# A change to a kernel

A Trainium2 kernel in raw Bass. Each change is traced through the code before it is run; then its result is given, and at the end why.

## The inputs

The reference program's inputs, by name, type and shape:

~~~text
r_item_emb_d128: float32 [2048, 128]
r_item_id: int32 [2048]
r_likes_level: int32 [2048]
r_views_level: int32 [2048]
r_item_seq: int32 [2048, 50]
L0_rec_item_table: float32 [91718, 128]
L0_rec_cate_table: float32 [11, 128]
L0_rec_mm_w: float32 [128, 128]
L0_rec_mm_b: float32 [128]
L0_rec_mm_ln_g: float32 [128]
L0_rec_mm_ln_b: float32 [128]
L0_rec_aw1: float32 [512, 64]
L0_rec_ab1: float32 [64]
L0_rec_aw2: float32 [64, 1]
L0_rec_ab2: float32 [1]
L0_rec_se_w1: float32 [5, 2]
L0_rec_se_b1: float32 [2]
L0_rec_se_w2: float32 [2, 5]
L0_rec_se_b2: float32 [5]
L0_rec_bil_W: float32 [4, 128, 128]
L0_rec_cross_K: float32 [2, 1920, 1920]
L0_rec_cross_bias: float32 [2, 1920]
L0_rec_w1: float32 [1920, 512]
L0_rec_b1: float32 [512]
L0_rec_ln1g: float32 [512]
L0_rec_ln1b: float32 [512]
L0_rec_w2: float32 [512, 256]
L0_rec_b2: float32 [256]
L0_rec_ln2g: float32 [256]
L0_rec_ln2b: float32 [256]
L0_rec_w3: float32 [256, 1]
L0_rec_b3: float32 [1]
~~~

## The kernel

This version passes the check below. Parts that the changes do not touch are left out, as marked.

~~~python
from contextlib import ExitStack
import concourse.bass as bass
from concourse import mybir
ALU = mybir.AluOpType
ACT = mybir.ActivationFunctionType
AX = mybir.AxisListType
F32 = mybir.dt.float32
F32R = mybir.dt.float32r
I32 = mybir.dt.int32
P = 128
EMB = 128
SEQ = 50
# ... lines 13 to 19 stand in the diff
NB = TPC * P
GRP = 10
SUB = 5
NG = SEQ // GRP
KG = 5
UNITS = FEATS // KG
# ... lines 26 to 31 stand in the diff
WEIGH_SPLIT = 4
LEAST = -3.0e38
MASKED = -1.0e9
DMA = 16
ROWS = {}
_at = 0
for _name, _n in (("mm_b", EMB), ("mm_g", EMB), ("mm_lb", EMB), ("ab1", HID), ("aw2", HID), ("b1", H1),
                  ("b2", H2), ("se_w1", 2 * FIELDS), ("se_b1", 2), ("se_w2", 2 * FIELDS), ("se_b2", FIELDS),
# ... lines 40 to 46 left out
for _name, _n in (("g1", 4), ("lb1", 4), ("g2", 2), ("lb2", 2), ("w3", 2), ("cb", 2 * FEATS), ("ab1t", 1), ("aw2h", 2)):
    COLS[_name] = (_at, _at + _n)
    _at += _n
NCOLS = _at
BLOCKS = 2 * FEATS * UNITS
# ... lines 52 to 72 stand in the diff
    where = []
    for j in range(TILES[0]):
        where.append([lead + NG * j + g for g in range(NG)])
    for c in range(1, CHUNKS):
        at = open_steps + STEPS * (c - 1)
# ... lines 78 to 90 stand in the diff
    for c in range(CHUNKS):
        if c:
            order.append(("r", c, FEATS - 1))
        for b in range(STREAM):
            w = c * STREAM + b
            if w + 2 < CHUNKS * STREAM:
                order.append(("w", w + 2))
            k = b - BLOCKS
            if k > 0 and c + 1 < CHUNKS:
                order.append(("r", c + 1, k - 1))
    return order
# ... lines 102 to 104 left out
def build(nc, idx_d, table_d, cate_d, embT_d, rows_d, cols_d, mmw_d, aw1_d, bil_d, kx_d, w1_d, w2_d, out_d, ntiles):
    assert sum(TILES) == ntiles
    with ExitStack() as ctx:
        def sb(name, shape, dt=F32):
            return ctx.enter_context(nc.sbuf_tensor(name, shape, dt))
        def ps(name, shape):
            return ctx.enter_context(nc.psum_tensor(name, shape, F32))
        def sem(name):
            return ctx.enter_context(nc.semaphore(name))
        dnn_d = nc.dram_tensor("dnn_scratch", (FEATS, P, ntiles, P), F32, kind="Internal").ap()
        img_d = nc.dram_tensor("img_scratch", (ntiles, P, EMB), F32, kind="Internal").ap()
# ... lines 116 to 119 left out
        tps = aps[:, 0:SUB * P]
        gps = aps[:, SUB * P:(SUB + 1) * P]
        hps = ps("hps", [P, 2 * 512])
        hsum = hps[:, 0:SUB * P]
        hscore = hps[:, SUB * P:SUB * P + GRP]
        X0h = sb("X0h", [P, FEATS, NB], F32R)
# ... lines 126 to 139 stand in the diff
        negT = sb("negT", [P, 2, P])
        keep = sb("keep", [P, 2, SEQ])
        mbias = sb("mbias", [P, 2, SEQ])
        sc = sb("sc", [P, NG, GRP])
        pw = sb("pw", [P, GRP])
        nmax = sb("nmax", [P, NG])
        corr = sb("corr", [P, NG])
        gsum = sb("gsum", [P, NG])
        rsum = sb("rsum", [P, NG])
# ... lines 149 to 153 left out
        rinv = tiny[:, 6:7]
        eps = tiny[:, 8:9]
        se2 = tiny[:, 17:19]
        z5 = tiny[:, 19:24]
# ... lines 158 to 164 stand in the diff
        frstd = sb("frstd", [P, TPC])
        se10 = sb("se10", [P, 2 * FIELDS])
        dn = sb("dn", [P, TPC * H1 // P, P])
        h1 = dn[:].rearrange("p f b -> p (f b)").rearrange("p (t n) -> p t n", t=TPC)
# ... lines 169 to 184 left out
        bil = sb("bil", [P, 4, EMB])
        w2 = sb("w2", [P, H1 // P, H2])
        aw1 = xnew[:, 0:4 * HID].rearrange("p (q n) -> p q n", q=4)
        img_rows = eT[:, 0, 0:IMG_ROWS].rearrange("p (q n) -> p q n", q=3)
        mmw = eT[:, 0, IMG_ROWS:IMG_ROWS + EMB]
# ... lines 190 to 207 left out
        img_sd_ready = sem("img_sd_ready")
        img_norm = sem("img_norm")
        img_gelu = sem("img_gelu")
        img_stored = sem("img_stored")
# ... lines 212 to 219 stand in the diff
        x_ready = sem("x_ready")
        x0_free = sem("x0_free")
        bank_free = sem("bank_free")
        mm_done = sem("mm_done")
# ... lines 224 to 227 left out
        feat_landed = [sem(f"feat_landed{i}") for i in range(SBUFS)]
        e_landed = [sem(f"e_landed{i}") for i in range(NG)]
# ... lines 230 to 237 left out
        p_ready = sem("p_ready")
        weighed = sem("weighed")
        e_free = sem("e_free")
# ... lines 241 to 248 stand in the diff
        fvar_ready = sem("fvar_ready")
        fsd_ready = sem("fsd_ready")
        tgt_ready = sem("tgt_ready")
# ... lines 252 to 265 left out
        probsT_ready = sem("probsT_ready")
        res_ready = sem("res_ready")
        out_stored = sem("out_stored")
# ... lines 269 to 275 stand in the diff
        def split_slot(w):
            return w % RING
        def span(c):
            return TILES[c] * P
        def e_sub(g, u, s):
            return e[:, g * GRP + 2 * s + u, :]
        block = ctx.enter_context(nc.Block())
        @block.sync
        def _(sp):
            sp.dma_start(idx_all[:], idx_d).then_inc(idx_in, DMA)
            sp.dma_start(dn[:].rearrange("p f b -> p (f b)"), embT_d).then_inc(img_in, DMA)
            sp.dma_start(mmw, mmw_d).then_inc(img_in, DMA)
            sp.dma_start(img_rows.rearrange("p q n -> p (q n)"), rows_d[:, 0:IMG_ROWS]).then_inc(img_in, DMA)
            sp.dma_start(rows[:], rows_d[:, IMG_ROWS:NROWS]).then_inc(consts_in, DMA)
            sp.dma_start(cols[:], cols_d).then_inc(consts_in, DMA)
# ... lines 291 to 299 stand in the diff
                    sp.dma_start(raw[:, slot, 0:width(item[1])], src).then_inc(raw_landed[slot], DMA)
                else:
                    c, k = item[1:]
                    if k == 0:
                        sp.wait_ge(dnn_stored, DMA * (BASE[c] + TILES[c] - TILES[0]))
                    src = dnn_d[k, :, BASE[c]:BASE[c] + TILES[c], :].rearrange("p t b -> p (t b)")
                    sp.dma_start(raw[:, slot, 0:span(c)], src).then_inc(raw_landed[slot], DMA)
            sp.wait_ge(res_ready, 1).then_inc(res_ready, -1)
            sp.dma_start(out_d, tgt[0:ntiles, :]).then_inc(out_stored, DMA)
            sp.wait_ge(out_stored, DMA)
        @block.gpsimd
        def _(pool):
# ... lines 312 to 321 left out
            def features(t):
                pool.wait_ge(S_free, 1).then_inc(S_free, -1)
                b = t % SBUFS
# ... lines 325 to 328 left out
            for t in range(ntiles):
                for g in range(NG):
                    if g == 2 and t + 1 < ntiles:
                        features(t + 1)
                    if t:
                        pool.wait_ge(e_free, 1).then_inc(e_free, -1)
                    for s in range(g * GRP, (g + 1) * GRP):
                        gather(e[:, s, :], table_d, t, s, e_landed[g])
        @block.tensor
        def _(pe):
            mm = nc.tensor.matmul
            def images():
                pe.wait_ge(img_in, 3 * DMA)
                for t in range(ntiles):
                    last = mm(xps[:, t // 4, (t % 4) * P:(t % 4 + 1) * P], dn[:, t, :], mmw, start=True, stop=True)
                last.then_inc(img_mm, 1)
            def transposes(t, g, u, swing=False):
                if u == 0:
                    pe.wait_ge(e_landed[g], (t + 1) * (DMA * GRP))
                pe.wait_ge(tp_free, 1).then_inc(tp_free, -1)
                for s in range(SUB):
                    last = nc.tensor.transpose(tps[:, s * P:(s + 1) * P], e_sub(g, u, s), ident[:])
                if swing:
                    pe.wait_ge(tgt_ready, 1).then_inc(tgt_ready, -1)
                    last = nc.tensor.transpose(gps, tgt[:], ident[:])
                last.then_inc(tp_ready, 1)
            def head_turn():
                pe.wait_ge(tgt_ready, 1).then_inc(tgt_ready, -1)
                pe.wait_ge(tp_free, 1).then_inc(tp_free, -1)
# ... lines 358 to 364 stand in the diff
                    if b == SUB * P:
                        last.then_inc(eT_free, 2)
                    for u in range(2):
                        last = mm(hsum[u * HID:(u + 1) * HID, a:b], A3[:], teT[:, u, a:b], start=False, stop=True)
# ... lines 369 to 374 stand in the diff
            def head_share(t):
                par = t % 2
                pe.wait_ge(tT_ready, 1).then_inc(tT_ready, -1)
                pe.wait_ge(bank4_free, 1).then_inc(bank4_free, -1)
                mm(mps[:, P:2 * P], A02[:], tT[:, par, :], start=True, stop=True)
                mm(mps[:, 2 * P:2 * P + 1], tT[:, par, :], avec[:], start=True, stop=True).then_inc(m_ready, 1)
            def tail_turn(t):
                pe.wait_ge(se_ready, 1).then_inc(se_ready, -1)
                pe.wait_ge(tp_free, 1).then_inc(tp_free, -1)
                for f in range(FIELDS):
                    last = nc.tensor.transpose(tps[:, f * P:(f + 1) * P], S[:, t % SBUFS, f, :], ident[:])
                last.then_inc(tp_ready, 1)
            def tail_bilinear():
                pe.wait_ge(seT_ready, 1).then_inc(seT_ready, -1)
                pe.wait_ge(bank4_free, 1).then_inc(bank4_free, -1)
                for i in range(4):
                    last = mm(mps[:, i * P:(i + 1) * P], bil[:, i, :], dn[:, i, :], start=True, stop=True)
                last.then_inc(m_ready, 1)
            def products(c, layer, n, kg):
                Xh, Xl = (X0h, X0l) if layer == 0 else (X1h, X1l)
                nb = span(c)
# ... lines 396 to 407 stand in the diff
                    if i == 0:
# ... lines 409 to 423 stand in the diff
                        elif k == 0:
                            pe.wait_ge(bank4_free, 1).then_inc(bank4_free, -1)
# ... lines 426 to 432 stand in the diff
                            if c + 1 < CHUNKS and k:
# ... lines 434 to 439 stand in the diff
            def fc_turn1(j, bank=FCB):
                pe.wait_ge(h1n_ready, 1).then_inc(h1n_ready, -1)
                if bank == FCB:
                    pe.wait_ge(bank4_free, 1).then_inc(bank4_free, -1)
                for k in range(H1 // P):
                    last = nc.tensor.transpose(xps[:, bank, k * P:(k + 1) * P], h1[:, j, k * P:(k + 1) * P], ident[:])
                last.then_inc(fT_ready, 1)
            def fc_w2(j, bank=FCB):
# ... lines 448 to 450 left out
                for k in range(H1 // P):
                    last = mm(xps[:, bank, 0:H2], h1_T(j)[:, k, :], w2[:, k, :], start=(k == 0), stop=(k == H1 // P - 1))
                last.then_inc(fmm_ready, 1)
            def fc_turn2(js, bank=FCB):
# ... lines 455 to 457 left out
                for k in range(H2 // P):
                    for i, j in enumerate(js):
                        at = (len(js) * k + i) * P
                        last = nc.tensor.transpose(xps[:, bank, at:at + P], h2(j)[:, k * P:(k + 1) * P], ident[:])
                last.then_inc(fT_ready, 1)
            def fc_w3(T):
                pe.wait_ge(g_ready, len(pairs(T))).then_inc(g_ready, -len(pairs(T)))
                pe.wait_ge(bank4_free, 1).then_inc(bank4_free, -1)
                for j in range(T):
                    for k in range(H2 // P):
                        last = mm(mps[:, j:j + 1], g2T([j], k)[:, 0, :], col("w3", k), start=(k == 0),
# ... lines 469 to 483 stand in the diff
                if p.share is not None:
                    head_share(p.share)
                if p.lift is not None:
                    tail_bilinear()
            def step(p):
                T, k = p.fc, p.k
                products(p.chunk, p.layer, p.n, 0)
                if T and 2 <= k < T + 2:
                    fc_turn1(k - 2)
                if T and k == T + 3:
                    fc_turn2(pairs(T)[0])
                if T > 2 and k == T + 4:
# ... lines 496 to 510 stand in the diff
                    head_turn()
                products(p.chunk, p.layer, p.n, 2)
                if T and 2 <= k < T + 2:
                    fc_w2(k - 2)
                if p.share is not None:
                    head_share(p.share)
                if p.lift is not None:
                    tail_bilinear()
            images()
            pe.wait_ge(ident_ok, 1)
            pe.wait_ge(consts_ok, 1)
            for p in opening:
                if p.lift == 0:
                    pe.wait_ge(late_in, 2 * DMA)
# ... lines 525 to 529 left out
            T = TILES[-1]
# ... lines 531 to 535 left out
            for q, js in enumerate(pairs(T)):
# ... lines 537 to 542 left out
        def _(act):
            af = nc.scalar.activation
            def done(ins):
                link(act, act_done, ins)
# ... lines 547 to 555 left out
            def head_fetch(t):
                b = t % SBUFS
                act.dma_start(S[:, b, 3, :], img_d[t]).then_inc(img_landed[b], DMA)
            def copy_eT(u, swing=None):
                act.wait_ge(tp_ready, 1).then_inc(tp_ready, -1)
                act.wait_ge(eT_free, 1).then_inc(eT_free, -1)
                if swing is not None:
# ... lines 563 to 572 left out
            def exps(g):
                act.wait_ge(sc_ready, 1).then_inc(sc_ready, -1)
                if g:
                    af(corr[:, g:g + 1], nmax[:, g - 1:g], ACT.Exp, scale=-1.0, bias=nmax[:, g:g + 1])
                done(af(pw[:], sc[:, g, :], ACT.Exp, bias=nmax[:, g:g + 1], accum_out=gsum[:, g:g + 1]))
                act.sem_inc(p_ready, 1)
            def weigh(g, part):
                for s in part:
                    x = e[:, g * GRP + s, :]
                    last = af(x, x, ACT.Copy, scale=pw[:, s:s + 1])
                if s == GRP - 1:
                    last.then_inc(weighed, 1)
            def tail_gate():
                act.wait_ge(gate_ready, 1).then_inc(gate_ready, -1)
                af(g5[:], g5[:], ACT.Exp, scale=-1.0).then_inc(gexp_ready, 1)
            def tail_copy(t):
                if 0 < t <= TILES[0]:
                    act.wait_ge(dn_free, 1).then_inc(dn_free, -1)
                elif t:
                    act.wait_ge(dnn_stored, DMA * (t - TILES[0]))
# ... lines 593 to 597 left out
            def tail_store(t):
                act.wait_ge(dn_full, 1).then_inc(dn_full, -1)
                act.dma_start(dnn_d[:, :, t, :].rearrange("f p b -> p f b"), dn[:, 0:FEATS, :]).then_inc(dnn_stored, DMA)
            def tail_hi(j):
                act.wait_ge(dn_full, 1).then_inc(dn_full, -1)
                af(X0h[:, :, j * P:(j + 1) * P], dn[:, 0:FEATS, :], ACT.Copy).then_inc(hi_done, 1)
            def w_hi(w):
                rs, n = raw_slot["w", w], width(w)
                act.wait_ge(raw_landed[rs], DMA).then_inc(raw_landed[rs], -DMA)
                if w > 1:
                    act.wait_ge(split_free, 1).then_inc(split_free, -1)
                af(Wh[:, split_slot(w), 0:n], raw[:, rs, 0:n], ACT.Copy).then_inc(hi_done, 1)
            def r_hi(c, k):
                rs = raw_slot["r", c, k]
                act.wait_ge(raw_landed[rs], DMA).then_inc(raw_landed[rs], -DMA)
                act.wait_ge(x0_free, 1).then_inc(x0_free, -1)
                af(X0h[:, k, 0:span(c)], raw[:, rs, 0:span(c)], ACT.Copy).then_inc(hi_done, 1)
            def x_hi(c, layer, n):
                act.wait_ge(xnew_ready, 1).then_inc(xnew_ready, -1)
                Xh = X1h if layer == 0 else X0h
                af(Xh[:, n, 0:span(c)], xnew[:, 0:span(c)], ACT.Copy).then_inc(xhi_done, 1)
# ... lines 619 to 621 left out
            def fc_gelu1(j, bank=FCB):
                act.wait_ge(fT_ready, 1).then_inc(fT_ready, -1)
                for k in range(H1 // P):
                    last = af(h1_T(j)[:, k, :], xps[:, bank, k * P:(k + 1) * P], ACT.Gelu, scale=col("g1", k), bias=col("lb1", k))
                done(last)
# ... lines 627 to 629 left out
            def fc_gelu2(js, bank=FCB):
                act.wait_ge(fT_ready, 1).then_inc(fT_ready, -1)
                n = len(js)
                for k in range(H2 // P):
                    last = af(g2T(js, k), xps[:, bank, n * k * P:n * (k + 1) * P].rearrange("p (t b) -> p t b", t=n),
                              ACT.Gelu, scale=col("g2", k), bias=col("lb2", k))
                done(last)
# ... lines 637 to 639 left out
            def unit(c, b):
                if c * STREAM + b + 2 < TOTAL:
                    w_hi(c * STREAM + b + 2)
            def opening_step(p):
                if p.fetch is not None:
                    head_fetch(p.fetch)
                if p.summed:
                    weigh(p.summed[1], range(WEIGH_SPLIT, GRP))
                if p.gate is not None:
                    tail_gate()
                if p.lift is not None:
                    tail_copy(p.lift)
                if p.grp:
                    copy_eT(0)
                    copy_eT(1, p.swing)
                elif p.swing is not None:
# ... lines 656 to 664 stand in the diff
                    r_hi(c, FEATS - 1)
                unit(c, 3 * k)
                if p.fetch is not None:
# ... lines 668 to 675 stand in the diff
                    tail_copy(p.lift)
                if p.grp:
                    copy_eT(0)
                unit(c, 3 * k + 1)
# ... lines 680 to 685 left out
                if p.pair is not None:
                    tail_store(p.pair)
                if p.grp:
                    copy_eT(1, p.swing)
# ... lines 690 to 702 stand in the diff
                    if k == 0:
                        x_hi(c, 1, FEATS - 1)
                    if c + 1 < CHUNKS and k:
                        r_hi(c + 1, k - 1)
            act.sem_inc(S_free, SBUFS)
# ... lines 708 to 720 left out
            T = TILES[-1]
# ... lines 722 to 725 left out
            for q, js in enumerate(pairs(T)):
# ... lines 727 to 730 left out
        def _(dve):
            v = nc.vector
            def done(ins):
                link(dve, dve_done, ins)
            def images():
                dve.wait_ge(img_mm, 1).then_inc(img_mm, -1)
                psum = xps[:].rearrange("p k n -> p (k n)").rearrange("p (t n) -> p t n", n=EMB)
                def wide(q):
                    return img_rows[:, q:q + 1, :].to_broadcast([P, ntiles, EMB])
                done(v.tensor_tensor(dn[:], psum, wide(0), ALU.add))
                for t in range(ntiles):
                    last = v.bn_stats(img_stats[:, t, :], dn[:, t, :])
                done(last)
                for t in range(ntiles):
                    last = v.bn_aggr(img_mv[:, t, :], img_stats[:, t, :])
                last.then_inc(img_var, 1)
                dve.wait_ge(img_sd_ready, 1).then_inc(img_sd_ready, -1)
                done(v.reciprocal(img_sd, img_sd))
                for t in range(ntiles):
                    last = v.tensor_scalar(dn[:, t, :], dn[:, t, :], img_mv[:, t, 0:1], img_sd[:, t:t + 1],
                                           ALU.subtract, ALU.mult)
                done(last)
                done(v.tensor_tensor(dn[:], dn[:], wide(1), ALU.mult))
                v.tensor_tensor(dn[:], dn[:], wide(2), ALU.add).then_inc(img_norm, 1)
            def head_aim(t):
                par, b = t % 2, t % SBUFS
                dve.wait_ge(img_landed[b], (t // SBUFS + 1) * DMA)
                dve.wait_ge(feat_landed[b], (t // SBUFS + 1) * (3 * DMA))
                done(v.tensor_tensor(tgt[:], S[:, b, 2, :], S[:, b, 3, :], ALU.add))
                dve.sem_inc(tgt_ready, 1)
                done(v.tensor_scalar(keep[:, par, :], idx_all[:, t, 0:SEQ], 0.0, None, ALU.not_equal))
                done(v.tensor_scalar(mbias[:, par, :], idx_all[:, t, 0:SEQ], 0.0, MASKED, ALU.is_equal, ALU.mult))
            def head_neg(t):
                par = t % 2
                dve.wait_ge(m_ready, 1).then_inc(m_ready, -1)
                done(v.tensor_scalar(negT[:, par, :], mps[:, P:2 * P], col("ab1t", 0), -1.0, ALU.add, ALU.mult))
                done(v.tensor_scalar(cb[:, par:par + 1], mps[:, 2 * P:2 * P + 1], aconst[:], None, ALU.add))
                dve.sem_inc(bank4_free, 1)
            def times_target(t, u):
                par = t % 2
                dve.wait_ge(eT_ready, 1).then_inc(eT_ready, -1)
                v.tensor_tensor(teT[:, u, :].rearrange("p (s b) -> p s b", s=SUB), eT[:, u, :].rearrange("p (s b) -> p s b", s=SUB),
                                tT[:, par:par + 1, :].to_broadcast([P, SUB, P]), ALU.mult).then_inc(te_ready, 1)
# ... lines 774 to 780 stand in the diff
                k = slice(g * GRP, (g + 1) * GRP)
# ... lines 782 to 788 stand in the diff
                v.tensor_scalar(nmax[:, g:g + 1], gmax[:], -1.0, before, ALU.mult, ALU.min).then_inc(sc_ready, 1)
            def softmax_sum(g):
                dve.wait_ge(p_ready, 1).then_inc(p_ready, -1)
                if g == 0:
                    done(v.tensor_copy(rsum[:, 0:1], gsum[:, 0:1]))
                else:
                    done(v.scalar_tensor_tensor(out=rsum[:, g:g + 1], in0=rsum[:, g - 1:g], scalar=corr[:, g:g + 1],
# ... lines 796 to 811 stand in the diff
                done(v.tensor_reduce(z5[:], S[:, b, :, :], AX.X, ALU.add))
                w1v = row("se_w1").rearrange("p (j f) -> p j f", j=2)
                done(v.scalar_tensor_tensor(out=se10[:].rearrange("p (j f) -> p j f", j=2),
                                            in0=z5[:].rearrange("p (o f) -> p o f", o=1).to_broadcast([P, 2, FIELDS]),
                                            scalar=1.0 / EMB, in1=w1v, op0=ALU.mult, op1=ALU.mult))
                done(v.tensor_reduce(se2[:], se10[:].rearrange("p (j f) -> p j f", j=2), AX.X, ALU.add))
                done(v.tensor_tensor(se2[:], se2[:], row("se_b1"), ALU.add))
                done(v.tensor_scalar(se2[:], se2[:], 0.0, None, ALU.max))
                w2v = row("se_w2").rearrange("p (f j) -> p f j", j=2)
                done(v.tensor_tensor(se10[:].rearrange("p (f j) -> p f j", j=2),
                                     se2[:].rearrange("p (o j) -> p o j", o=1).to_broadcast([P, FIELDS, 2]), w2v, ALU.mult))
                done(v.tensor_reduce(g5[:], se10[:].rearrange("p (f j) -> p f j", j=2), AX.X, ALU.add))
                done(v.tensor_tensor(g5[:], g5[:], row("se_b2"), ALU.add))
                dve.sem_inc(gate_ready, 1)
            def tail_gate_apply(t):
                b = t % SBUFS
                dve.wait_ge(gexp_ready, 1).then_inc(gexp_ready, -1)
                done(v.tensor_scalar(g5[:], g5[:], 1.0, None, ALU.add))
                done(v.reciprocal(g5[:], g5[:]))
                done(v.tensor_tensor(S[:, b, :, :], S[:, b, :, :],
                                     g5[:].rearrange("p (f o) -> p f o", o=1).to_broadcast([P, FIELDS, EMB]), ALU.mult))
                dve.sem_inc(se_ready, 1)
            def tail_pairs():
                dve.wait_ge(m_ready, 1).then_inc(m_ready, -1)
                at = FIELDS
                for i in range(4):
                    n = FIELDS - 1 - i
                    v.tensor_tensor(dn[:, at:at + n, :], dn[:, i + 1:FIELDS, :],
                                    mps[:, i * P:(i + 1) * P].rearrange("p (o b) -> p o b", o=1).to_broadcast([P, n, P]),
                                    ALU.mult).then_inc(dve_done, 1)
                    at += n
# ... lines 843 to 845 left out
            def tail_lo(j):
                dve.wait_ge(hi_done, 1).then_inc(hi_done, -1)
                hi = X0h[:, :, j * P:(j + 1) * P].bitcast(F32)
                done(v.tensor_tensor(X0l[:, :, j * P:(j + 1) * P], dn[:, 0:FEATS, :], hi, ALU.subtract))
                dve.sem_inc(dn_free, 1)
# ... lines 851 to 868 stand in the diff
            def x_scale(c, layer, n):
                nb = span(c)
                dve.wait_ge(sum_done, 1).then_inc(sum_done, -1)
                dve.wait_ge(mm_done, 1).then_inc(mm_done, -1)
                v.scalar_tensor_tensor(out=xnew[:, 0:nb], in0=xps[:, n % BANKS, 0:nb], scalar=col("cb", layer * FEATS + n),
                                       in1=xnew[:, 0:nb], op0=ALU.add, op1=ALU.mult).then_inc(scaled, 1)
            def x_end(c, layer, n):
# ... lines 876 to 878 left out
                if layer == 1:
                    done(v.tensor_tensor(xnew[:, 0:nb], xnew[:, 0:nb], X1h[:, n, 0:nb].bitcast(F32), ALU.add))
                    done(v.tensor_tensor(xnew[:, 0:nb], xnew[:, 0:nb], X1l[:, n, 0:nb].bitcast(F32), ALU.add))
                dve.sem_inc(xnew_ready, 1)
            def x_lo(c, layer, n):
                nb = span(c)
                Xh, Xl = (X1h, X1l) if layer == 0 else (X0h, X0l)
                dve.wait_ge(xhi_done, 1).then_inc(xhi_done, -1)
                done(v.tensor_tensor(Xl[:, n, 0:nb], xnew[:, 0:nb], Xh[:, n, 0:nb].bitcast(F32), ALU.subtract))
                dve.sem_inc(x_ready, 1)
            def unit(c, b):
                if c * STREAM + b + 2 < TOTAL:
                    w_lo(c * STREAM + b + 2)
            def unit_out(c, b):
                if c * STREAM + b + 2 < TOTAL:
# ... lines 894 to 900 left out
            def fc_norm(j, x):
                return v.tensor_scalar(x, x, fmv[:, j, 0:1], frstd[:, j:j + 1], ALU.subtract, ALU.mult)
# ... lines 903 to 906 left out
            def fc_bias2(j, bank=FCB):
                dve.wait_ge(fmm_ready, 1).then_inc(fmm_ready, -1)
                done(v.tensor_tensor(h2(j), xps[:, bank, 0:H2], row("b2"), ALU.add))
# ... lines 910 to 917 left out
            def fc_logits(c):
                dve.wait_ge(fmm_ready, 1).then_inc(fmm_ready, -1)
                done(v.tensor_scalar(logits[:, BASE[c]:BASE[c] + TILES[c]], mps[:, 0:TILES[c]], row("b3"), None, ALU.add))
                dve.sem_inc(bank4_free, 1)
            def h1_bias(b):
                done(v.tensor_tensor(h1[:, b, :], xps[:, b, :], row("b1"), ALU.add))
                dve.sem_inc(bank_free if b < BANKS else bank4_free, 1)
            def h1_rest(c):
                dve.wait_ge(mm_done, 1).then_inc(mm_done, -1)
                for b in range(1, TILES[c]):
                    h1_bias(b)
                if TILES[c] < BANKS:
                    dve.sem_inc(bank_free, BANKS - TILES[c])
            def opening_step(p):
                if p.neg is not None:
# ... lines 933 to 944 stand in the diff
                if p.gate is not None:
                    tail_gate_apply(p.gate)
                if p.fold is not None:
                    tail_fold(p.fold)
                if p.aim is not None:
                    head_aim(p.aim)
                if p.pair is not None:
                    tail_lo(p.pair)
            def step(p):
                c, k, T = p.chunk, p.k, p.fc
                prev = (c, p.layer, p.n - 1) if p.n else (c, 0, FEATS - 1) if p.layer else None
                if c and k == 0:
                    r_lo(c, FEATS - 1)
                unit(c, 3 * k)
                if prev:
                    x_sum(c, prev[2])
                unit_out(c, 3 * k)
                if T and k == 0:
                    h1_rest(c - 1)
                if prev:
                    x_scale(*prev)
                if T and 3 <= k < T + 3:
                    fc_bias2(k - 3)
                if p.neg is not None:
                    head_neg(p.neg)
                if prev:
                    x_end(*prev)
                if T and k == T + 2:
                    fc_stats(T - 1, h2(T - 1))
# ... lines 974 to 999 stand in the diff
                    tail_fold(p.fold)
                if p.aim is not None:
                    head_aim(p.aim)
# ... lines 1003 to 1012 left out
            def w1_stage(c):
                for k in range(FEATS):
                    if k == 0:
                        x_sum(c, FEATS - 1)
                        x_scale(c, 1, FEATS - 1)
                        x_end(c, 1, FEATS - 1)
                    if k == FEATS - 1:
                        dve.wait_ge(mm_done, 1).then_inc(mm_done, -1)
                        h1_bias(0)
                    unit(c, BLOCKS + k)
                    unit_out(c, BLOCKS + k)
                    if k == 0:
# ... lines 1025 to 1034 stand in the diff
            done(v.tensor_copy(A02[:, HID:2 * HID], A02[:, 0:HID]))
            part = xnew[:, 4 * HID:5 * HID]
            done(v.tensor_tensor(part, A02[:, 0:HID], row("aw2"), ALU.mult))
            done(v.tensor_reduce(avec[:], part, AX.X, ALU.add))
            done(v.tensor_tensor(part, row("ab1"), row("aw2"), ALU.mult))
            done(v.tensor_reduce(aconst[:], part, AX.X, ALU.add))
            done(v.tensor_tensor(aconst[:], aconst[:], row("ab2"), ALU.add))
            done(v.tensor_copy(A3[:], aw1[:, 3, :]))
            done(v.tensor_tensor(A12[:], aw1[:, 1, :], aw1[:, 2, :], ALU.subtract))
            done(v.tensor_scalar(col("cb", 0, FEATS), col("cb", 0, FEATS), 1.0, None, ALU.add))
# ... lines 1045 to 1053 left out
            dve.sem_inc(x_ready, FEATS)
# ... lines 1055 to 1058 left out
            c, T = CHUNKS - 1, TILES[-1]
# ... lines 1060 to 1076 left out
            done(v.tensor_scalar(probs[:], probs[:], 1.0, None, ALU.add))
# ... lines 1078 to 1082 left out
def kernel(**inputs):
# ... lines 1084 to 1098 left out
    host = {
# ... lines 1100 to 1108 left out
        "cross_K": x["cross_K"].reshape(2, UNITS, KG, P, FEATS, P).transpose(0, 4, 1, 3, 2, 5)
                   .reshape(2 * FEATS * UNITS, P, KG * P),
# ... lines 1111 to 1123 left out
~~~

## The check

Each version is built for the chip and then run in the instruction-level simulator with its race detector on. The run must end, and the outputs must be finite and agree with the reference within bounds. A version can fail by a data race, a semaphore race, a deadlock, NaN or inf, wrong values, a read of memory that it has not written, or a refusal by the build. The simulator fills memory that was never written with NaN and refuses most reads of bytes that still belong to an earlier tile.

## Change 1, to the kernel above

~~~diff
--- before.py
+++ after.py
@@ -13,7 +13,7 @@
 HID = 64
 FIELDS = 5
 FEATS = FIELDS + FIELDS * (FIELDS - 1) // 2
-TILES = (2, 3, 4, 4, 3)
+TILES = (4, 4, 4, 4)
 CHUNKS = len(TILES)
 BASE = tuple(sum(TILES[:c]) for c in range(CHUNKS))
 TPC = max(TILES)
@@ -26,6 +26,7 @@
 H1 = 512
 H2 = 256
 RING = 3
+WRING = 5
 SBUFS = 3
 BANKS = 3
 EPS = 1e-5
@@ -52,21 +53,21 @@
 STREAM = BLOCKS + FEATS
 STEPS = 2 * FEATS
 GROUP_STEPS = {
-    4: [[1 + 6 * j + g for g in range(NG)] for j in range(4)],
-    3: [[1 + 8 * j + g + g // 3 for g in range(NG)] for j in range(3)],
-    2: [[1 + 12 * j + 2 * g for g in range(NG)] for j in range(2)],
+    4: [[6 * j + g for g in range(NG)] for j in range(4)],
+    3: [[8 * j + g + g // 3 for g in range(NG)] for j in range(3)],
+    2: [[12 * j + 2 * g for g in range(NG)] for j in range(2)],
 }
 class Step:
     def __init__(self, chunk, k):
         self.chunk, self.k = chunk, k
         self.layer, self.n = (None, None) if chunk is None else divmod(k, FEATS)
-        self.grp = self.open = self.summed = None
+        self.grp = self.open = self.rate = self.summed = None
         self.fetch = self.aim = self.swing = self.share = self.neg = None
         self.fold = self.gate = self.lift = self.pair = None
         self.fc = TILES[chunk - 1] if chunk else 0
 def make_plan():
     lead = 3
-    open_steps = lead + NG * TILES[0] + 5
+    open_steps = lead + NG * TILES[0] + 6
     plan = [Step(None, k) for k in range(open_steps)]
     for c in range(CHUNKS):
         plan += [Step(c, k) for k in range(STEPS)]
@@ -78,13 +79,13 @@
         where += [[at + k for k in ks] for ks in GROUP_STEPS[TILES[c]]]
     for t, ks in enumerate(where):
         for g, k in enumerate(ks):
-            plan[k].grp = plan[k + 1].open = plan[k + 2].summed = (t, g)
+            plan[k].grp = plan[k + 1].open = plan[k + 2].rate = plan[k + 3].summed = (t, g)
         s, last = ks[0], ks[-1]
         plan[s - 3].aim = plan[s - 2].swing = plan[s - 1].share = plan[s].neg = t
         plan[max(s - 5, 0)].fetch = t
-        plan[last + 2].fold = plan[last + 3].gate = plan[last + 4].lift = plan[last + 5].pair = t
+        plan[last + 3].fold = plan[last + 4].gate = plan[last + 5].lift = plan[last + 6].pair = t
         if t >= SBUFS:
-            assert max(s - 5, 0) > where[t - SBUFS][-1] + 4
+            assert max(s - 5, 0) > where[t - SBUFS][-1] + 5
     return plan[:open_steps], [plan[open_steps + STEPS * c:open_steps + STEPS * (c + 1)] for c in range(CHUNKS)]
 def load_order():
     order = [("w", 0), ("w", 1)]
@@ -126,14 +127,16 @@
         X0l = sb("X0l", [P, FEATS, NB], F32R)
         X1h = sb("X1h", [P, FEATS, NB], F32R)
         X1l = sb("X1l", [P, FEATS, NB], F32R)
-        raw = sb("raw", [P, RING, KG * P])
+        raw_at = -(-nc.sbuf_base // 32) * 32
+        raw = sb("raw", [P, WRING, KG * P])
+        assert nc.sbuf_base == raw_at + 4 * WRING * KG * P
+        Wl = nc.alloc_sbuf_tensor_at("Wl", [P, WRING, KG * P], F32R, offset=raw_at)
         Wh = sb("Wh", [P, RING, KG * P], F32R)
-        Wl = sb("Wl", [P, RING, KG * P], F32R)
         xnew = sb("xnew", [P, NB])
         e = sb("e", [P, NG * GRP, EMB])
         eT = sb("eT", [P, 2, SUB * P])
         teT = sb("teT", [P, 2, SUB * P])
-        hidT = teT[:, 0, :]
+        hidT = sb("hidT", [P, SUB * P])
         idx_all = sb("idx_all", [P, ntiles, SEQ + 3], I32)
         S = sb("S", [P, SBUFS, FIELDS, EMB])
         tT = sb("tT", [P, 2, P])
@@ -158,7 +161,6 @@
         g5 = tiny[:, 24:29]
         fstats = tiny[:, 29:35]
         acc = sb("acc", [P, 2, EMB])
-        hist = sb("hist", [P, EMB])
         tgt = sb("tgt", [P, EMB])
         fmv = sb("fmv", [P, TPC, 2])
         fsd = sb("fsd", [P, TPC])
@@ -212,8 +214,9 @@
         img_landed = [sem(f"img_landed{i}") for i in range(SBUFS)]
         act_done = sem("act_done")
         dve_done = sem("dve_done")
-        raw_landed = [sem(f"raw_landed{i}") for i in range(RING)]
-        raw_free = sem("raw_free")
+        raw_landed = [sem(f"raw_landed{i}") for i in range(WRING)]
+        w_free = sem("w_free")
+        r_free = sem("r_free")
         split_free = sem("split_free")
         hi_done = sem("hi_done")
         w_ready = sem("w_ready")
@@ -241,8 +244,9 @@
         sum_done = sem("sum_done")
         scaled = sem("scaled")
         hid_ready = sem("hid_ready")
-        hps_free = sem("hps_free")
+        hscore_free = sem("hscore_free")
         score_ready = sem("score_ready")
+        hist_done = sem("hist_done")
         lo_done = sem("lo_done")
         bank4_free = sem("bank4_free")
         m_ready = sem("m_ready")
@@ -269,7 +273,7 @@
         NCONST = 4
         opening, chunks = make_plan()
         order = load_order()
-        raw_slot = {item: i % RING for i, item in enumerate(order)}
+        raw_slot = {item: i % WRING for i, item in enumerate(order)}
         TOTAL = CHUNKS * STREAM
         def width(w):
             return KG * P if w % STREAM < BLOCKS else H1
@@ -291,9 +295,12 @@
             sp.dma_start(aw1, aw1_d.rearrange("(q p) n -> p q n", p=P)).then_inc(consts_in, DMA)
             sp.dma_start(bil[:], bil_d.rearrange("i d e -> d i e")).then_inc(late_in, DMA)
             sp.dma_start(w2[:], w2_d.rearrange("(k p) n -> p k n", p=P)).then_inc(late_in, DMA)
-            for item in order:
+            for i, item in enumerate(order):
                 slot = raw_slot[item]
-                sp.wait_ge(raw_free, 1).then_inc(raw_free, -1)
+                if i >= WRING and order[i - WRING][0] == "w":
+                    sp.wait_ge(w_free, 1).then_inc(w_free, -1)
+                elif i >= WRING:
+                    sp.wait_ge(r_free, 1).then_inc(r_free, -1)
                 if item[0] == "w":
                     c, b = divmod(item[1], STREAM)
                     src = kx_d[b] if b < BLOCKS else w1_d[(b - BLOCKS) * P:(b - BLOCKS + 1) * P, :]
@@ -358,7 +365,6 @@
                 nc.tensor.transpose(gps, tgt[:], ident[:]).then_inc(tp_ready, 1)
             def hidden():
                 pe.wait_ge(te_ready, 2).then_inc(te_ready, -2)
-                pe.wait_ge(hps_free, 1).then_inc(hps_free, -1)
                 for a, b in ((0, 512), (512, SUB * P)):
                     for u in range(2):
                         last = mm(hsum[u * HID:(u + 1) * HID, a:b], A12[:], eT[:, u, a:b], start=True, stop=False)
@@ -369,6 +375,7 @@
                 last.then_inc(h_ready, 1)
             def score():
                 pe.wait_ge(hid_ready, 1).then_inc(hid_ready, -1)
+                pe.wait_ge(hscore_free, 1).then_inc(hscore_free, -1)
                 for s in range(SUB):
                     last = mm(hscore[:, 2 * s:2 * s + 2], hidT[:, s * P:(s + 1) * P], col("aw2h", 0, 2), start=True, stop=True)
                 last.then_inc(score_ready, 1)
@@ -396,12 +403,14 @@
                 out = xps[:, n % BANKS, 0:nb]
                 if kg == 0:
                     pe.wait_ge(bank_free, 1).then_inc(bank_free, -1)
+                w = c * STREAM + (layer * FEATS + n) * UNITS + kg
+                low = raw_slot["w", w]
                 pe.wait_ge(w_ready, 1).then_inc(w_ready, -1)
                 for i in range(KG):
                     k = kg * KG + i
                     if n == 0:
                         pe.wait_ge(x_ready, 1).then_inc(x_ready, -1)
-                    wh, wl = Wh[:, kg, i * P:(i + 1) * P], Wl[:, kg, i * P:(i + 1) * P]
+                    wh, wl = Wh[:, kg, i * P:(i + 1) * P], Wl[:, low, i * P:(i + 1) * P]
                     m0 = mm(out, wh, Xh[:, k, 0:nb], start=(k == 0), stop=False)
                     m1 = mm(out, wh, Xl[:, k, 0:nb], start=False, stop=False)
                     m2 = mm(out, wl, Xh[:, k, 0:nb], start=False, stop=(k == FEATS - 1))
@@ -409,15 +418,18 @@
                         m0.then_inc(split_free, 1)
                         if c and layer == 0 and n == 0 and kg == 0:
                             m1.then_inc(x0_free, 1)
+                        if w:
+                            m2.then_inc(w_free, 1)
                 if kg == UNITS - 1:
                     m2.then_inc(mm_done, 1)
             def w1_products(c):
                 T = TILES[c]
+                assert T > 1
                 tiles = [b for b in (0, 1, 3, 2) if b < T]
                 for k in range(FEATS):
                     pe.wait_ge(w_ready, 1).then_inc(w_ready, -1)
                     pe.wait_ge(x_ready, 1).then_inc(x_ready, -1)
-                    s = k % RING
+                    s, low = k % RING, raw_slot["w", c * STREAM + BLOCKS + k]
                     for b in tiles:
                         if k == 0 and b < BANKS:
                             pe.wait_ge(bank_free, 1).then_inc(bank_free, -1)
@@ -426,7 +438,7 @@
                         out = xps[:, b, :]
                         xh, xl = X0h[:, k, b * P:(b + 1) * P], X0l[:, k, b * P:(b + 1) * P]
                         m0 = mm(out, xh, Wh[:, s, 0:H1], start=(k == 0), stop=False)
-                        m1 = mm(out, xh, Wl[:, s, 0:H1], start=False, stop=False)
+                        m1 = mm(out, xh, Wl[:, low, 0:H1], start=False, stop=False)
                         m2 = mm(out, xl, Wh[:, s, 0:H1], start=False, stop=(k == FEATS - 1))
                         if b == 0:
                             m0.then_inc(split_free, 1)
@@ -434,6 +446,8 @@
                                 m1.then_inc(x0_free, 1)
                             if k == FEATS - 1:
                                 m2.then_inc(mm_done, 1)
+                        if b == 1:
+                            m0.then_inc(w_free, 1)
                 m2.then_inc(mm_done, 1)
                 for b in range(T, BANKS):
                     pe.wait_ge(bank_free, 1).then_inc(bank_free, -1)
@@ -469,15 +483,14 @@
                                   stop=(k == H2 // P - 1))
                 last.then_inc(fmm_ready, 1)
             def opening_step(p):
+                if p.rate:
+                    score()
+                if p.open:
+                    hidden()
                 if p.lift is not None:
                     tail_turn(p.lift)
-                if p.open:
-                    hidden()
                 if p.grp:
                     transposes(*p.grp, 0)
-                if p.open:
-                    score()
-                if p.grp:
                     transposes(*p.grp, 1, p.swing is not None)
                 elif p.swing is not None:
                     head_turn()
@@ -496,15 +509,15 @@
                     fc_turn2(pairs(T)[1])
                 if T and k == T + 5:
                     fc_w3(T)
+                if p.rate:
+                    score()
+                if p.open:
+                    hidden()
                 if p.lift is not None:
                     tail_turn(p.lift)
-                if p.open:
-                    hidden()
                 if p.grp:
                     transposes(*p.grp, 0)
                 products(p.chunk, p.layer, p.n, 1)
-                if p.open:
-                    score()
                 if p.grp:
                     transposes(*p.grp, 1, p.swing is not None)
                 elif p.swing is not None:
@@ -656,9 +669,9 @@
                     copy_tT(p.swing)
                 if p.pair is not None:
                     tail_hi(p.pair)
-                if p.open:
-                    exps(p.open[1])
-                    weigh(p.open[1], range(0, WEIGH_SPLIT))
+                if p.rate:
+                    exps(p.rate[1])
+                    weigh(p.rate[1], range(0, WEIGH_SPLIT))
             def step(p):
                 c, k, T = p.chunk, p.k, p.fc
                 if c and k == 0:
@@ -668,8 +681,8 @@
                     head_fetch(p.fetch)
                 if p.summed:
                     weigh(p.summed[1], range(WEIGH_SPLIT, GRP))
-                if p.layer and p.n == 0:
-                    x_hi(c, 0, FEATS - 1)
+                if p.n or p.layer:
+                    x_hi(*((c, p.layer, p.n - 1) if p.n else (c, 0, FEATS - 1)))
                 if p.gate is not None:
                     tail_gate()
                 if p.lift is not None:
@@ -690,13 +703,11 @@
                 elif p.swing is not None:
                     copy_tT(p.swing)
                 unit(c, 3 * k + 2)
-                if p.n:
-                    x_hi(c, p.layer, p.n - 1)
                 if T and k in (1, T + 2):
                     fc_sd(T)
-                if p.open:
-                    exps(p.open[1])
-                    weigh(p.open[1], range(0, WEIGH_SPLIT))
+                if p.rate:
+                    exps(p.rate[1])
+                    weigh(p.rate[1], range(0, WEIGH_SPLIT))
             def w1_stage(c):
                 for k in range(FEATS):
                     unit(c, BLOCKS + k)
@@ -774,7 +785,7 @@
             def hidden_max(t):
                 par = t % 2
                 dve.wait_ge(h_ready, 1).then_inc(h_ready, -1)
-                v.tensor_tensor(hidT.rearrange("p (s b) -> p s b", s=SUB), hsum.rearrange("p (s b) -> p s b", s=SUB),
+                v.tensor_tensor(hidT[:].rearrange("p (s b) -> p s b", s=SUB), hsum.rearrange("p (s b) -> p s b", s=SUB),
                                 negT[:, par:par + 1, :].to_broadcast([P, SUB, P]), ALU.max).then_inc(hid_ready, 1)
             def softmax_max(t, g):
                 par = t % 2
@@ -782,7 +793,7 @@
                 dve.wait_ge(score_ready, 1).then_inc(score_ready, -1)
                 done(v.scalar_tensor_tensor(out=sc[:, g, :], in0=hscore, scalar=cb[:, par:par + 1], in1=keep[:, par, k],
                                             op0=ALU.add, op1=ALU.mult))
-                dve.sem_inc(hps_free, 1)
+                dve.sem_inc(hscore_free, 1)
                 done(v.tensor_tensor(sc[:, g, :], sc[:, g, :], mbias[:, par, k], ALU.add))
                 done(v.tensor_reduce(gmax[:], sc[:, g, :], AX.X, ALU.max))
                 before = nmax[:, g - 1:g] if g else -LEAST
@@ -796,16 +807,31 @@
                                                 in1=gsum[:, g:g + 1], op0=ALU.mult, op1=ALU.add))
                 if g == NG - 1:
                     done(v.reciprocal(rinv[:], rsum[:, g:g + 1]))
+            def history_sum(g, out, a, b, n):
+                at = g * GRP
+                x = e[:, at + a:at + a + n, :]
+                v.tensor_tensor(x if out is None else out, x if out is None else e[:, at + a, :],
+                                e[:, at + b:at + b + n, :] if out is None else e[:, at + b, :], ALU.add).then_inc(hist_done, 1)
+            def history_step():
+                dve.wait_ge(hist_done, 1).then_inc(hist_done, -1)
+            def history_end(par, g):
+                history_step()
+                if g:
+                    done(v.scalar_tensor_tensor(out=acc[:, par, :], in0=acc[:, par, :], scalar=corr[:, g:g + 1],
+                                                in1=e[:, g * GRP, :], op0=ALU.mult, op1=ALU.add))
+                dve.sem_inc(e_free, 1)
             def history(t, g):
                 par = t % 2
                 softmax_sum(g)
                 dve.wait_ge(weighed, 1).then_inc(weighed, -1)
-                x = e[:, g * GRP:(g + 1) * GRP, :].rearrange("p s d -> p d s")
-                done(v.tensor_reduce(hist[:] if g else acc[:, par, :], x, AX.X, ALU.add))
-                dve.sem_inc(e_free, 1)
-                if g:
-                    done(v.scalar_tensor_tensor(out=acc[:, par, :], in0=acc[:, par, :], scalar=corr[:, g:g + 1],
-                                                in1=hist[:], op0=ALU.mult, op1=ALU.add))
+                history_sum(g, None, 0, 5, 5)
+                history_step()
+                history_sum(g, None, 0, 2, 2)
+                history_step()
+                history_sum(g, None, 0, 1, 1)
+                history_step()
+                history_sum(g, acc[:, par, :] if g == 0 else e[:, g * GRP, :], 0, 4, 1)
+                history_end(par, g)
             def tail_fold(t):
                 b = t % SBUFS
                 done(v.tensor_scalar(S[:, b, 4, :], acc[:, t % 2, :], rinv[:], None, ALU.mult))
@@ -851,18 +877,17 @@
             def w_lo(w):
                 rs, slot, n = raw_slot["w", w], split_slot(w), width(w)
                 dve.wait_ge(hi_done, 1).then_inc(hi_done, -1)
-                v.tensor_tensor(Wl[:, slot, 0:n], raw[:, rs, 0:n], Wh[:, slot, 0:n].bitcast(F32),
+                v.tensor_tensor(Wl[:, rs, 0:n], raw[:, rs, 0:n], Wh[:, slot, 0:n].bitcast(F32),
                                 ALU.subtract).then_inc(lo_done, 1)
             def w_out():
                 dve.wait_ge(lo_done, 1).then_inc(lo_done, -1)
                 dve.sem_inc(w_ready, 1)
-                dve.sem_inc(raw_free, 1)
             def r_lo(c, k):
                 rs = raw_slot["r", c, k]
                 dve.wait_ge(hi_done, 1).then_inc(hi_done, -1)
                 done(v.tensor_tensor(X0l[:, k, 0:span(c)], raw[:, rs, 0:span(c)], X0h[:, k, 0:span(c)].bitcast(F32), ALU.subtract))
                 dve.sem_inc(x_ready, 1)
-                dve.sem_inc(raw_free, 1)
+                dve.sem_inc(r_free, 1)
             def x_sum(c, n):
                 nb = span(c)
                 v.tensor_tensor(xnew[:, 0:nb], X0h[:, n, 0:nb].bitcast(F32), X0l[:, n, 0:nb].bitcast(F32), ALU.add).then_inc(sum_done, 1)
@@ -933,12 +958,12 @@
                     head_neg(p.neg)
                 if p.summed:
                     history(*p.summed)
+                if p.rate:
+                    softmax_max(*p.rate)
                 if p.open:
                     hidden_max(p.open[0])
                 if p.pair is not None:
                     tail_pairs()
-                if p.open:
-                    softmax_max(*p.open)
                 if p.grp:
                     times_target(p.grp[0], 0)
                     times_target(p.grp[0], 1)
@@ -974,26 +999,24 @@
                     dve.sem_inc(fvar_ready, 1)
                 if p.summed:
                     history(*p.summed)
+                if p.rate:
+                    softmax_max(*p.rate)
                 if p.open:
                     hidden_max(p.open[0])
                 unit(c, 3 * k + 1)
                 unit_out(c, 3 * k + 1)
-                if p.layer and p.n == 0:
+                if prev:
                     x_lo(*prev)
                 if T and k == T + 5:
                     fc_logits(c - 1)
                 if p.pair is not None:
                     tail_pairs()
-                if p.open:
-                    softmax_max(*p.open)
                 if p.grp:
                     times_target(p.grp[0], 0)
                 unit(c, 3 * k + 2)
                 unit_out(c, 3 * k + 2)
                 if p.grp:
                     times_target(p.grp[0], 1)
-                if p.n:
-                    x_lo(*prev)
                 if p.gate is not None:
                     tail_gate_apply(p.gate)
                 if p.fold is not None:
@@ -1025,10 +1048,9 @@
                         x_lo(c, 1, FEATS - 1)
                     if c + 1 < CHUNKS and k:
                         r_lo(c + 1, k - 1)
-            dve.sem_inc(raw_free, RING)
             dve.sem_inc(bank_free, BANKS)
             dve.sem_inc(bank4_free, 1)
-            dve.sem_inc(hps_free, 1)
+            dve.sem_inc(hscore_free, 1)
             done(v.memset(eps[:], EPS))
             dve.wait_ge(consts_in, (NCONST - 1) * DMA)
             done(v.tensor_tensor(A02[:, 0:HID], aw1[:, 0, :], aw1[:, 2, :], ALU.add))
~~~

### Trace

1. Inventory, in diff order.
- `TILES` becomes (4,4,4,4), so `ntiles` = 16 still equals 2+3+4+4+3; CHUNKS = 4.
- `WRING = 5`.
- `GROUP_STEPS[4]` starts at 6j instead of 1+6j. A `rate` field sits between open and summed. fold, gate, lift and pair move to last+3..last+6. `open_steps` adds 6 instead of 5.
- `raw` gets 5 slots, `Wl` is placed on the same bytes, `hidT` gets its own tensor, and `hist` goes.
- `raw_free` splits into `w_free` (from PE) and `r_free` (from DVE). `hps_free` becomes `hscore_free`. `hist_done` is new.
- SP waits by the kind of item i-5.
- PE: `hidden` loses its bank wait and `score` gains one; `Wl[:, low]`; `w_free` increments; score now precedes hidden.
- ACT and DVE: `x_hi`/`x_lo` move earlier, exps and weigh follow rate, and history becomes a tree of adds.

2. Space. `raw`+`Wl` was 2·3·640·4 = 15360 B; now 5·640·4 = 12800 B. `hidT` adds 2560 B, `hist` drops 512 B. Net is -512 B, before at most 31 B of alignment. No growth worth summing.

3. Aliased slot: who orders it? DMA writes `raw[:, slot]`; ACT waits `raw_landed` and reads; DVE waits `hi_done` and writes `Wl[:, rs]` over the same elements it reads, at the same offsets. Two SBUF inputs exclude the two-port mode, so the elementwise overlap is exact. PE reads after `w_ready`. Block w's first `m2` posts `w_free` for w-1, and matmuls complete in program order, so every read of w-1 is over. In `w1_products` the `b == 1` `m0` does the same for the previous block. The reload is ordered.

4. Does the 5-slot stream stall? In the W1 stage the order runs W14 r11 W15 r12 W16 r13 | r14 W17. r13 needs W14 freed, hence the first `m2` of the next chunk's block 0. That needs `w_ready` (DVE stage k=13), x_ready for X0[0] (r_lo at k=1), and bank 0, released by `h1_bias(0)` ahead of the last r_lo. All are available. W17 needs W15 freed, hence block 1 begun, whose `w_ready` came at stage k=14. The only item between on PE is `transposes(t,0,0)`, whose `tp_free` is older. No cycle here.

5. History tree, group 0: 0..4 += 5..9; 0..1 += 2..3; 0 += 1; then 0+4. Sum of ten rows is complete. Each add waits for `hist_done` of the previous one, and `e_free` follows the final read. For g=0, `acc` is written by the last add and waited on in `history_end`.

6. `hsum` without its wait. Hidden of step k+1 follows score of step k+1 on PE, and that score waits `hid_ready`, posted by the DVE max that read `hsum`. `hscore` shares the second bank of `hps` with columns 512..639 of `hsum`. Score writes after the hsum read. Could hidden(g+1) write while DVE reads `hscore` for g? PE issues score, then hidden, with only `te_ready` between. `times_target` for that group ran in the preceding DVE step, before `softmax_max`. So hidden's matmuls at 512..639 can overlap DVE's read of `hscore` in the same bank and partitions. Is anything between them? `score()` waits `hscore_free` only before its own write; `hidden` waits `te_ready` alone. In opening, tile 0, step 5 holds rate (0,0) and open (0,1), and nothing orders them. The Trainium skill's PSUM page says a TensorE write against a VectorE read in one bank and quadrant is an error even at disjoint columns. `hscore` starts at column 640 of a 1024-column tensor, and columns 512..1023 are one 2 KiB bank. Timing matters: the 512..639 part comes after four 512-column matmuls, while the DVE read is ten columns long. A possible conflict, depending on how the checker treats banks.

7. Bank 4 tokens under the new step numbers. Starts s = 0,6,12,18 put share at s-1 = 29 (previous chunk), 5, 11, 17; lift at 9,15,21,27; neg at 0,6,12,18. Formerly share lay at 0,6,12,18 for four tiles. The fc work has T = `TILES[chunk-1]` = 4 from chunk 1 on: `fc_turn1(k - 2)` and `fc_w2(k - 2)` run for k = 2..5. Does share at k=5 meet `fc_w2(3)`?

8. PE, chunk 1, step 5: `products(...,0)`; `fc_turn1(3)` takes `bank4_free`; products 1; products 2; `fc_w2(3)` writes `xps[:, bank, 0:H2]`; then `head_share` does `pe.wait_ge(bank4_free, 1)`. The fc_w2 result is read by `fc_bias2(3)`, which DVE runs under `3 <= k < T + 3` with `k - 3`, so at step 6. Its releasing line is left out, but the bank cannot be given away before that read.

9. Can DVE reach `fc_bias2(3)` in step 6? Its first call there is `unit(c, 18)`, so `w_lo(20)` within the chunk, waiting `hi_done` from ACT's `w_hi(20)`. That waits `split_free`. Every block w > 1 takes one token and every block's first `m0` gives one, so w_hi(20) needs block 18's `m0`. Could a hidden initial token loosen that? Slot 20 % 3 = 2 holds block 17, whose reads are only finished once block 18 has begun; an extra token would be unsafe. (Chunk offsets shift both counts alike.) Block 18 is `products(...,0)` of PE step 6, behind `head_share` of step 5.

10. Cycle: PE head_share(5) → bank4_free → DVE fc_bias2(3) → DVE unit(18) → ACT w_hi(20) → split_free → PE products of step 6 → PE head_share(5). In the earlier schedule share lay at 6, after PE had issued block 18, so DVE could drain; with T = 3 fc_w2 ended at 4. The shift by one closes the ring.

11. Other coincidences. Opening: share and lift meet at s+9, but opening DVE starts its next step with `head_neg`, with no weight unit ahead, so `tail_bilinear` gets its token. Chunk step 9: `fc_w3` is drained by `fc_logits` in the same DVE step, before lift's wait matters. Shares 11 and 17 lie clear of fc. In chunk 0, T = 0, so step 5 passes there.

12. Weighing. The ring of step 10 holds on every schedule once chunk 1 reaches step 5. The hscore/hsum bank overlap of step 6 comes earlier but needs a particular timing or a bank-wide checker. The forecast is a hang in chunk 1, with the bank conflict as second candidate.

Verdict before the run: it deadlocks (chance of passing: 7 in 100).

### Result

The version failed with a data race.

~~~text
PsumBankConflict: PSUM bank conflict (core 0): PE WRITE(hps) and the earlier DVE READ(hps) both use PSUM bank 7, partitions 0-31, and nothing orders them: the earlier instruction is DVE instruction #74 and engine PE is only synchronized with DVE instructions through #73.
Prior Instruction I-17758 : DVE TensorScalarPtr out=[dt.float32@sc_set:[[50, 128], [1, 10]]] in=[dt.float32@hps_set+640:[[1024, 128], [1, 10]], dt.float32@tiny_set:[[35, 128], [1, 1]], dt.float32@keep_set:[[100, 128], [1, 10]]] op0=AluOpType.add reverse0=False op1=AluOpType.mult reverse1=False apply_transpose=False is_tensor_scalar_addr=False is_scalar_tensor_tensor=True is_tensor_tensor_scan=False negate_second_output=False  update:S[dve_done]++1
Current Instruction I-3711 :  PE Matmult out=[dt.float32@hps_set+512:[[1024, 64], [1, 128]]] in=[dt.float32@eT_set+512:[[1280, 128], [1, 128]], dt.float32@A12_set:[[64, 128], [1, 64]]] start_tensor_calc=True stop_tensor_calc=False tile_size=(128, 64) tile_position=(0, 0) 
~~~

## Trying a fix

Step 6: PE's A12 write to `hps`+512 and DVE's `hscore` read at `hps`+640 share bank 7; `hidden` needs the token. Step 10's ring, unreached, starts with `GROUP_STEPS`. Share at step 29 also holds `bank4_free` across `w1_products`. Both need the former starts.

~~~diff
--- before.py
+++ after.py
@@ -54,7 +54,7 @@
 STEPS = 2 * FEATS
 GROUP_STEPS = {
-    4: [[6 * j + g for g in range(NG)] for j in range(4)],
-    3: [[8 * j + g + g // 3 for g in range(NG)] for j in range(3)],
-    2: [[12 * j + 2 * g for g in range(NG)] for j in range(2)],
+    4: [[1 + 6 * j + g for g in range(NG)] for j in range(4)],
+    3: [[1 + 8 * j + g + g // 3 for g in range(NG)] for j in range(3)],
+    2: [[1 + 12 * j + 2 * g for g in range(NG)] for j in range(2)],
 }
 class Step:
@@ -366,4 +366,5 @@
             def hidden():
                 pe.wait_ge(te_ready, 2).then_inc(te_ready, -2)
+                pe.wait_ge(hscore_free, 1).then_inc(hscore_free, -1)
                 for a, b in ((0, 512), (512, SUB * P)):
                     for u in range(2):
@@ -376,5 +377,4 @@
             def score():
                 pe.wait_ge(hid_ready, 1).then_inc(hid_ready, -1)
-                pe.wait_ge(hscore_free, 1).then_inc(hscore_free, -1)
                 for s in range(SUB):
                     last = mm(hscore[:, 2 * s:2 * s + 2], hidT[:, s * P:(s + 1) * P], col("aw2h", 0, 2), start=True, stop=True)
~~~

Each `hidden` takes the token that the preceding `softmax_max` returns, and score(g) follows hidden(g), so bank 7 is handed over in both directions. DVE runs `softmax_max` before `hidden_max`, so no ring forms. Shares return to 0, 6, 12 and 18; the last `pair` lands at 29, inside 30 steps. The left-out closing code for four tiles and the five-slot stream at chunk edges remain the risks. Chance of passing: 66 in 100.

The patched version passed the check.

The run confirms the order on bank 7; the patched version was not run on a chip. The patch cures the race, but also holds back `hidden`'s matmuls at columns 0 to 511, which `hscore` does not touch. It gives up the starts at `6 * j`. That hunk was not tested alone, and both rings rest on left-out lines. "Both need the former starts" was not shown, since no other place for `head_share` was tried. Its present place at the end of a step would not do in the `neg` step of a start at 6, 12 or 18. There PE would first wait in `transposes` with `u = 1` for `tp_free`. If `copy_eT(0)` gives that token, as the names suggest, it comes after ACT's `x_hi`, which waits for DVE's `x_end`, which follows `head_neg`. A place right after `products(..., 0)` in that step remains untried.

## Why change 1 failed

The deciding rule is in the Trainium skill's PSUM page: accesses by two engines to one bank and quadrant must be ordered, even at disjoint columns. Before the change, `hidden()` waited for `hps_free`, which DVE gave only after reading `hscore`. On a chip an actual overlap raises `PSUM_COLLISION` and can corrupt the read. Nothing prevents it there either, though its timing was not run.

The trace in hindsight. Step 6 reached the pair and the rule, then called it "a possible conflict, depending on how the checker treats banks", and step 12 ranked it second. The four matmuls of 512 columns before it are delay, not order. The race detector needs only a missing wait, and the opening meets that on every schedule.

The ring of steps 8 to 10 was not run; its link through `fc_bias2` rests on an unseen release.

Step 7 listed share at 29 but never tested it, and step 11 passed on. `head_share` there takes `bank4_free`, and `head_neg`, which frees it, comes only at step 0 of the next chunk. With four tiles, `w1_products` needs that token for b = 3, while DVE's `w1_stage` waits for its `mm_done`. If the W1 stage runs between chunks, as the names suggest, this is a deadlock at the end of chunk 0, earlier than the one forecast (not run). Step 4's "All are available" would then fail too, since `h1_bias(0)` in the W1 stage waits for that same `mm_done`.

The patched version has neither ring: `1 + 6 * j` puts share at 0, 6, 12, 18 and neg one step later in the same chunk. Its pass does not show that either ring would have closed.

To carry over. When a wait guarding a PSUM tensor is narrowed to one sub-view, list every view that touches each bank and 32-partition quadrant, and find what orders each pair of accesses there by two engines. Such a pair that no wait orders counts as a certain race for the detector, however far apart the timing looks.
